# A change to a kernel

A Trainium2 kernel in raw Bass for eight cores. Each change is traced through the code before it is run; then its result is given, and at the end why.

## The inputs

From the reference program:

~~~python
kernel_name = 'mk_hybrid_d1_jaxref_1024_1b0abb'
~~~

The reference program's inputs, by name, type and shape, before any split over the cores:

~~~text
L0_attn_a_x: float32 [8, 2048, 1024]
L0_attn_a_Wq: float32 [1024, 1024]
L0_attn_a_Wk: float32 [1024, 1024]
L0_attn_a_Wv: float32 [1024, 1024]
L0_attn_a_Wo: float32 [1024, 1024]
L0_attn_a_bo: float32 [1024]
L0_attn_a_lambda_q1: float32 [64]
L0_attn_a_lambda_k1: float32 [64]
L0_attn_a_lambda_q2: float32 [64]
L0_attn_a_lambda_k2: float32 [64]
L0_attn_a_delta_gain: float32 [8]
L0_attn_a_cos_head_delta: float32 [8]
L0_attn_a_cos_logit_scale_raw: float32 []
L0_attn_a_subln_weight: float32 [128]
L0_attn_b_W_qkv: float32 [1024, 3072]
L0_attn_b_W_o: float32 [1024, 1024]
L0_ffn_kernel: float32 [1024, 1024]
L0_ffn_bias: float32 [1024]
L0_ffn_a: float32 [1024, 16]
L0_ffn_b: float32 [16, 1024]
~~~

## The kernel

This version passes the check below. Parts that the changes do not touch are left out, as marked.

~~~python
import contextlib
import math
import numpy as np
import concourse.bass as bass
import concourse.mybir as mybir
from concourse.bass_utils import run_bass_kernel_spmd
F32 = mybir.dt.float32
BF16 = mybir.dt.bfloat16
AX = mybir.AxisListType.X
OP = mybir.AluOpType
AF = mybir.ActivationFunctionType
N_CORES = 8
T = 2048
D = 1024
NCH = 8
QT = 512
NQT = T // QT
HA = 8
HB = 16
LAMBDA_INIT = 0.5
COS_MAX = 15.0
ALPHA = 0.5
RMS_EPS = 1e-5
LN_EPS = 1e-5
COS_EPS = 1e-6
EXPB_SHIFT = -4.0
MAGIC = 12582912.0
QA = 256
NKS = 8
E_RING = 4
G_RING = 3
S_RING = 3
EB_RING = 4
QB_RING = 3
T1_RING = (4, 3)
T2_RING = (2, 1)
VA = 129
VB = 65
NTB = T // 128
NUA = NQT * 2 * HA
NSA = NUA * NKS
def ap_of(t, offset, dims):
    return bass.AP(t.tensor if isinstance(t, bass.AP) else t, offset, dims)
def cols_bc(ap, n):
    return bass.AP(ap.tensor, ap.offset, [list(ap.ap[0]), list(ap.ap[1]), [0, n]])
def rows_bc(ap, n):
    return bass.AP(ap.tensor, ap.offset, [list(ap.ap[0]), [0, n], list(ap.ap[1])])
def col_bc(ap, n):
    return bass.AP(ap.tensor, ap.offset, [list(ap.ap[0]), [0, n]])
def every(ap, first, pitch, n):
    return bass.AP(ap.tensor, ap.offset + first, [list(ap.ap[0]), [pitch, n]])
def rows_of(dram, b, n=128):
    return ap_of(dram, b * n * D, [[D, n], [1, D]])
def blocks_of(ap, n):
    return bass.AP(ap.tensor, ap.offset, [list(ap.ap[0]), [128, n], [1, 128]])
def w_cols(dram, c0, n):
    return ap_of(dram, c0, [[D, 128], [128 * D, NCH], [1, n]])
def split(ap, n):
    m = ap.ap[1][1] // n
    return bass.AP(ap.tensor, ap.offset, [list(ap.ap[0]), [m, n], [1, m]])
def flat(ap):
    return bass.AP(ap.tensor, ap.offset, [list(ap.ap[0]), [1, ap.ap[1][1] * ap.ap[2][1]]])
def pair_of(ap):
    return bass.AP(ap.tensor, ap.offset, [list(ap.ap[0]), [VA, 2], [1, 128]])
def ring(n, i):
    return i % n, 16 * (i // n + 1)
# ... lines 67 to 70 left out
    def qk(kind, t, h):
        nonlocal g
        seq.append(("grp", kind, g, t, h, len(norms)))
        late.append(len(norms))
        norms.append((kind, g, t, h))
        g += 1
        if len(late) > 1:
            seq.append(("norm", late.pop(0)))
    def v(t, hf, tb):
        nonlocal g
        seq.append(("grp", "v", g, t, hf, tb))
        while late:
            seq.append(("norm", late.pop(0)))
        seq.append(("vout", g, t, hf, tb))
        g += 1
# ... lines 86 to 95 left out
        def next_v():
            t, hf, tb = todo.pop(0)
            v(t, hf, tb)
            if pair == 0 and hf == 1 and tb == 3:
                seq.extend(("dturn", 8 + 4 * t + i, g - 1) for i in range(4))
            if pair == 1:
                seq.append(("quant",))
# ... lines 103 to 127 left out
    def __init__(self):
        self.gens, self.calls, self.clock, self.credit, self.out = [], [], 0, 0.0, []
        self.n_ln = NTB
        self.group_bank, self.n_lora = [], 0
        self.banks = []
        self.turned, self.kept = set(), set()
        self.ln_at, self.f_at, self.l_at = {}, {}, {}
        self.made = set()
        self.o_at = {}
        self.turn_steps = 1
    def put(self, *label):
        self.out.append(label)
    def later(self, steps, fn):
        self.calls.append((self.clock + steps, fn))
# ... lines 142 to 145 left out
        for _, fn in due:
# ... lines 147 to 156 left out
    def take_bank(self):
        name, before = self.banks.pop(0)
        j = len(self.group_bank)
        self.group_bank.append((name, before))
        self.banks.append((name, j))
        return j
# ... lines 163 to 176 left out
    def layer_norm(self, b, second, then):
        i = self.n_ln
        self.n_ln += 1
        self.ln_at[b, second] = i
        self.put("ln_ag", b, i)
        def scale():
            self.put("ln_sc", b, i)
            self.later(4, apply)
        def apply():
            self.put("ln_ap", b, i, second)
            then(i)
        self.later(1, scale)
    def turn_ln(self, b, i):
        self.put("ln_turn", b, i)
        self.later(self.turn_steps, lambda: self.turned.add((b, i)))
# ... lines 192 to 216 left out
    def quant(self, pieces):
        for _ in range(pieces):
            self.put("quant")
            yield 0
    def prepare(self, pieces):
        for _ in range(pieces):
            self.put("prep")
            yield 0
# ... lines 225 to 243 left out
    def keep(self, b, i):
        self.put("xn3_st" if b // 4 == 2 else "xs_turn", b, i)
        self.kept.add(b)
# ... lines 247 to 263 left out
    def close(self, g, groups, first):
        e = groups[g - first]
        self.put("p_end", g)
        self.made.add(e)
        if e == ("k", NQT - 1, HA - 1):
            self.put("wo_load", g)
    def after_b(self, t):
        four = range(4 * t, 4 * t + 4)
        for b in four:
            yield from self.out_proj(b, False)
            self.layer_norm(b, "b2", lambda i, b=b: self.turn_ln(b, i))
        for b in four:
            yield from self.ffn(b, "b2", False)
            self.put("out_st", b)
            if b + 4 < NTB:
                self.put("xload", b + 4)
QUANT_PIECES = 71
PREP_PIECES = 34
QUANT_EARLY = 48
def project_order():
    def heads(kind, t):
        return [(kind, t, h) for h in range(HA)]
    def values(t):
        return [("v", t, hf, tb) for hf in range(2) for tb in range(4)]
    ahead = heads("k", 0) + heads("k", 1) + values(0) + heads("q", 0) + heads("q", 1)
    behind = [e for two in zip(values(1), heads("k", 2)) for e in two] + values(2) + heads("q", 2)
    return ahead, behind + heads("k", 3) + values(3) + heads("q", 3)
LAST_PAIR = 8
PACE_B = (4.2, 3, 3, 3.4)
# ... lines 293 to 295 left out
    def step(key, rate, cap):
        p.out = work.setdefault(key, [])
        p.step(rate, cap)
# ... lines 299 to 340 left out
def build_program():
# ... lines 342 to 345 left out
    def dram_in(name, shape):
        di[name] = nc.dram_tensor(name, list(shape), F32, kind="ExternalInput").ap()
# ... lines 348 to 364 left out
    d_out = nc.dram_tensor("out", [T, D], F32, kind="ExternalOutput").ap()
    d_x2t = nc.dram_tensor("x2", [T, D], F32, kind="Internal").ap()
    d_xn3 = nc.dram_tensor("xn3", [T, D], BF16, kind="Internal").ap()
    d_amax = nc.dram_tensor("amax", [128], F32, kind="Internal").ap()
    def sem(name):
        return base.enter_context(nc.semaphore(name))
    def sems(name, n):
        return [sem(f"{name}{i}") for i in range(n)]
    def sb(name, shape, dtype, stack=None):
        return (stack or base).enter_context(nc.sbuf_tensor(name, list(shape), dtype))
    def ps(name, stack, cols=QT):
        return stack.enter_context(nc.psum_tensor(name, [128, cols], F32))
    K = sb("K", (128, HA, T), BF16)
    V = sb("V", (128, 16, HB * VB), BF16)
    Q = sb("Q", (128, HA, T), BF16)
    wq = sb("wq", (128, NCH, D), BF16)
    x = sb("x", (128, 4, D), F32)
    xn = [sb(f"xn{i}", (128, NCH, QT), BF16) for i in range(2)]
    fab = sb("fab", (128, NCH, 16), BF16)
    cst = sb("cst", (128, 8), F32)
    wsc = sb("wsc", (128, 1), F32)
    lam = sb("lam", (128, 1), F32)
    gs = sb("gs", (128, HA), F32)
    cvec = sb("cvec", (128, HA), F32)
    lnc = sb("lnc", (128, HA), F32)
    c1e6 = sb("c1e6", (128, HA), F32)
    qscale = sb("qscale", (128, 2), F32)
    am = sb("am", (128, 160), F32)
    st = sb("st", (128, NTB, 18), F32)
    nident = sb("nident", (128, 128), BF16)
    Qn2 = sb("Qn", (128, 4, 128), BF16)
    Qn = [flat(Qn2[:, 2 * i:2 * i + 2, :]) for i in range(2)]
    lneps, lntiny, mhalf, shiftb, mone = (cst[:, i:i + 1] for i in range(5))
    s1 = contextlib.ExitStack()
    W3 = [sb(f"w3_{n}", (128, NCH, D), BF16, s1) for n in "qkv"]
    blk = sb("c_blk", (128, 128), BF16, s1)
    ident = sb("c_ident", (128, 128), BF16, s1)
    sc = sb("sc", (128, 400), F32, s1)
    sqb = [sb(f"sqb{i}", (128, QT), BF16, s1) for i in range(2)]
    rn = [sb(f"rn{i}", (128, QT), F32, s1) for i in range(2)]
    p1 = contextlib.ExitStack()
    pqk = [ps(f"pqk{i}", p1) for i in range(4)]
    pss = [ps(f"pss{i}", p1) for i in range(2)]
    pT = [ps(f"pT{i}", p1) for i in range(2)]
    p1.close()
    s1.close()
    s2 = contextlib.ExitStack()
    Wo = sb("Wo", (128, NCH, D), BF16, s2)
    fbb = sb("fbb", (128, D), BF16, s2)
    sel = sb("sel", (128, 128), BF16, s2)
    wkb0 = sb("wkb0", (128, NCH, D // 2), BF16, s2)
    lora = [sb(f"lora{i}", (128, 128), BF16, s2) for i in range(2)]
    s2a = contextlib.ExitStack()
    E = [sb(f"E{i}", (128, 2, 2, QA), BF16, s2a) for i in range(E_RING)]
    Sx = [sb(f"Sx{i}", (128, 2, 2 * QA), F32, s2a) for i in range(S_RING)]
    Gt = [sb(f"Gt{i}", (128, 2 * QA), BF16, s2a) for i in range(G_RING)]
    Yt = [sb(f"Yt{i}", (128, 2, 2 * VA), F32, s2a) for i in range(2)]
    z = sb("z", (128, 2, 128), F32, s2a)
    zz = sb("zz", (128, 2, 128), F32, s2a)
    yt = [sb(f"yt{i}", (128, 2, 128), BF16, s2a) for i in range(3)]
    cu = [sb(f"cu{i}", (128, 12), F32, s2a) for i in range(2)]
    s2a.close()
    qb = [sb(f"qb{i}", (128, QT), BF16, s2) for i in range(QB_RING)]
    qp = [sb(f"qp{i}", (128, QT), BF16, s2) for i in range(QB_RING)]
    perm = nident
    wvb = sb("wvb", (128, NCH, D), BF16, s2)
    Q0 = sb("Q0", (128, HA, QT), BF16, s2)
    ytb = [sb(f"ytb{i}", (128, 4, 128), BF16, s2) for i in range(2)] + [Qn2]
    tri = sb("c_tri", (128, 128), BF16, s2)
    rb = [sb(f"rb{i}", (128, 8), F32, s2) for i in range(2)]
    p2 = contextlib.ExitStack()
    pL = [ps(f"pL{i}", p2) for i in range(4)]
    pD = ps("pD", p2)
    pY = [ps(f"pY{i}", p2) for i in range(2)]
    pB = ps("pB", p2)
    p2.close()
    pS = [base.enter_context(nc.psum_tensor(f"pS{i}", [128, 2, QT], F32)) for i in range(2)]
    pBc = ps("pBc", base)
    pYb = [ps(f"pYb{i}", base) for i in range(2)]
    pBb = ps("pBb", base)
    bank_of = {"pB": pB[:, :], "pBb": pBb[:, :], "pBc": pBc[:, :]}
    for k in range(4):
        bank_of[f"pS{k}"] = pS[k // 2][:, k % 2, :]
    xm = [ap_of(xn[1][:, :, :], xn[1][:, :, :].offset + 1024 * i,
                [list(xn[1][:, :, :].ap[0]), [1, D]]) for i in range(4)]
    xnT = xn[0]
    Vb = V[:, :, :]
    Vf = V[:, :, :].bitcast(F32)
    def late_v(first):
        return ap_of(Vf, 8 * HB * VB // 2 + first, [list(Vf.ap[0]), [1, QT]])
    def q_tile(t):
        return Q[:, :, QT * t:QT * (t + 1)]
    EB = [xn[1][:, 2 * i:2 * i + 2, :] for i in range(EB_RING)]
    xb2 = [wvb[:, i, :] for i in range(4)]
    wk2 = [wkb0[:, :, :], q_tile(2)]
    wo2 = wk2
    xs = [q_tile(0), q_tile(1), K[:, :, QT * 3:QT * 4], xn[0][:, :, :]]
    Q2 = [Q0[:, :, :], q_tile(0), q_tile(1), q_tile(3)]
    cosb = [late_v(1024 * t) for t in range(2)] + [x[:, t, 0:QT] for t in range(2)]
    sinb = [late_v(1024 * t + QT) for t in range(2)] + [x[:, t, QT:2 * QT] for t in range(2)]
    early = [late_v(2048 + QT * i) for i in range(4)]
    late_ro = [x[:, 2 + i // 2, QT * (i % 2):QT * (i % 2 + 1)] for i in range(4)]
    Kf = K[:, :, :].bitcast(F32)
    def t1_of(n, t):
        return split(early[n % 4] if t < 2 else late_ro[n % 3], 2)
    def t2_of(n, t):
        return Kf[:, 4 + 2 * (n % 2):6 + 2 * (n % 2), QT:QT + QT // 2] if t < 2 else split(late_ro[3], 2)
    def heads_of_v(b, pitch, n, h0, nh):
        ap = V[:, b, :]
        return bass.AP(ap.tensor, ap.offset + pitch * h0, [list(ap.ap[0]), [pitch, nh], [1, n]])
    seq1, norms, n_grp1 = order_one()
    blocks = [(t, c, j) for t in range(NQT) for c in range(HB // 2) for j in range(4 * t + 4)]
    NB = len(blocks)
# ... lines 478 to 488 left out
    def turned(g):
        n = qk_no[groups2[g]]
        return pYb[n % 2][:, :] if g < len(ahead) else qp[n % QB_RING][:, :]
    def bank2(g):
        if g < len(ahead):
            return bank_of[f"pS{g % 4}"]
        return (pBb, pBc)[g % 2][:, :]
    def qa_unit(u):
        t, qs, h = u // (2 * HA), u // HA % 2, u % HA
        return h, slice(QT * t + QA * qs, QT * t + QA * (qs + 1))
    def on_pe(s):
        return s % 2 == 1
    def q_lo(t, j):
        return max(0, 128 * j - QT * t)
    def ln_rows(second, b):
        if second == "a2":
            return xm[b % 2]
        if second == "a3":
            return xm[2 + b % 2]
        return xb2[b % 4]
    d_x, d_w = sems("d_x", 4), sems("d_w", 6)
    d_c, d_sc, d_fa, d_fk, d_am = (sem(n) for n in ("d_c", "d_sc", "d_fa", "d_fk", "d_am"))
    d_nid, d_tri, d_wo = sem("d_nid"), sem("d_tri"), sem("d_wo")
    d_t1, d_yn, d_xt, d_x3 = sems("d_t1", 4), sems("d_yn", 4), sems("d_xt", 4), sems("d_x3", 4)
    d_x2, d_xs, d_yb, d_xb, d_out_s = (sems(n, 4) for n in ("d_x2", "d_xs", "d_yb", "d_xb", "d_out"))
    consts, ln_ag, ln_rs, ln_ap = (sem(n) for n in ("consts", "ln_ag", "ln_rs", "ln_ap"))
    turn_a, turn_v, t_act, t_ve = (sem(n) for n in ("turn_a", "turn_v", "t_act", "t_ve"))
    grp, evac, sq, ss, lnd, rs = (sem(n) for n in ("grp", "evac", "sq", "ss", "lnd", "rs"))
    sc_v, sc_a, lnc_a = sem("sc_v"), sem("sc_a"), sem("lnc_a")
    v_own, p_own = sem("v_own"), sem("p_own")
    qz, qz_r = sem("qz"), sem("qz_r")
    nid_v, z_po, wo_v, rows_v = (sem(n) for n in ("nid_v", "z_po", "wo_v", "rows_v"))
    qn, s_d, s_g, s_l, s_s, s_a, s_p, s_e, s_y = (
        sem(n) for n in ("qn", "s_d", "s_g", "s_l", "s_s", "s_a", "s_p", "s_e", "s_y"))
    yev, zz_po, rms_v, yt_po = (sem(n) for n in ("yev", "zz_po", "rms_v", "yt_po"))
    bg_mm, bg_ev = sem("bg_mm"), sem("bg_ev")
    g3, qb_a, p_ev, ro_w, ro_po = (sem(n) for n in ("g3", "qb_a", "p_ev", "ro_w", "ro_po"))
    pm3, d_perm, d_cs, d_qp = sem("pm3"), sem("d_perm"), sems("d_cs", 4), sems("d_qp", QB_RING)
    def qp_landed(n):
        return 64 * len(range(n, n_pm - 1, -QB_RING))
    vone, wo_po = sem("vone"), sem("wo_po")
    b_s, b_e, b_m, b_y, b_n, b_yt = (sem(n) for n in ("b_s", "b_e", "b_m", "b_y", "b_n", "b_yt"))
    def x_landed(b, stage):
        return 16 * (b // 4 + 1) + {"one": 0, "a": 64, "b": 128}[stage]
    def tensor_program(pe):
        def wait_turned(t):
            if t < 2:
                pe.wait_ge(t_act, 4 * t + 4)
                pe.wait_ge(t_ve, 4 * t + 4)
            else:
                for i in range(4):
                    pe.wait_ge(d_t1[i], 16 * (t - 1))
# ... lines 541 to 543 left out
        for e in seq1:
            if e[0] == "turn":
                b = e[1]
                pe.wait_ge(ln_ap, b + 1)
                for k in range(2):
                    if b:
                        pe.wait_ge((t_act, t_ve)[k], b)
                    for c in range(4):
                        col = 128 * (4 * k + c)
                        m = pe.matmul(pT[k][:, 128 * c:128 * (c + 1)], wq[:, b % 8, col:col + 128],
                                      ident[:, :], start=True, stop=True)
                    m.then_inc((turn_a, turn_v)[k], 1)
            elif e[0] == "grp":
# ... lines 557 to 559 left out
                i_w = {"q": 0, "k": 2, "v": 4}[kind] + (p if kind == "v" else p // 4)
                if i_w not in seen_w:
                    seen_w.add(i_w)
                    pe.wait_ge(d_w[i_w], 16)
                if t not in seen_t:
                    seen_t.add(t)
                    wait_turned(t)
                for c in range(NCH):
# ... lines 568 to 574 left out
            elif e[0] == "norm":
# ... lines 576 to 579 left out
                pe.matmul(pss[n % 2][:, :], blk[:, :], sqb[n % 2][:, :], start=True,
                          stop=True).then_inc(ss, 1)
        def background(label):
            kind = label[0]
# ... lines 584 to 591 left out
            def wait_bank():
                if before == "tanh":
                    pe.wait_ge(s_g, NSA)
                elif before == "exp":
                    pe.wait_ge(b_e, NB)
                elif before == "proj":
                    pe.wait_ge(p_ev, len(groups2))
                elif before is not None:
                    pe.wait_ge(bg_ev, before + 1)
# ... lines 601 to 623 left out
            elif kind == "o_bias":
                _, b, hf, _ = label
                if b == 0 and hf == 0:
                    pe.wait_ge(z_po, 1)
                    pe.wait_ge(d_fk, 160)
                pe.matmul(bank, sel[:, :], fbb[:, 512 * hf:512 * (hf + 1)], start=False,
                          stop=True).then_inc(bg_mm, 1)
            elif kind == "l_mm":
                _, b, c, _ = label
                if c == 0:
                    if b == 0 and not second:
                        pe.wait_ge(qz, 8)
                    if second:
# ... lines 637 to 642 left out
                if c == NCH - 1:
                    m.then_inc(bg_mm, 1)
            elif kind == "f_mm":
                _, b, hf, c, _ = label
                if c == 0:
                    wait_bank()
                pe.matmul(bank, xnT[:, c, 128 * (b % 4):128 * (b % 4 + 1)],
                          wq[:, c, 512 * hf:512 * (hf + 1)], start=c == 0, stop=False)
            else:
                _, b, hf, _ = label
                k, jl = l_at["b" if second else "a", b]
                pe.wait_ge(bg_ev, jl + 1)
                pe.matmul(bank, lora[k % 2][:, :], fbb[:, 512 * hf:512 * (hf + 1)], start=False,
                          stop=True).then_inc(bg_mm, 1)
        def step_l(s):
            h, qsl = qa_unit(s // NKS)
            if s >= 2:
                pe.wait_ge(s_s, s - 1)
                if on_pe(s):
                    pe.wait_ge(s_p, (s - 2) // 2 + 1)
            for jj in range(2):
                j = 2 * (s % NKS) + jj
                js, cs = slice(128 * j, 128 * (j + 1)), slice(QA * jj, QA * (jj + 1))
                pe.matmul(pL[2 * (s % 2)][:, cs], K[0:64, h, js], Q[0:64, h, qsl], start=True,
                          stop=True, tile_position=(0, 0))
                m = pe.matmul(pL[2 * (s % 2) + 1][:, cs], K[64:128, h, js], Q[64:128, h, qsl],
                              start=jj == 0 or not on_pe(s), stop=not on_pe(s),
                              tile_position=(64, 0), skip_group_check=on_pe(s))
            m.then_inc(s_l, 1)
        def step_a(s):
            pe.wait_ge(s_g, s + 1)
            pe.matmul(pL[2 * (s % 2) + 1][:, :], nident[:, :], Gt[s % G_RING][:, :], start=False,
                      stop=True, skip_group_check=True).then_inc(s_a, 1)
        def step_d(s):
            u = s // NKS
            h, _ = qa_unit(u)
            if s:
                pe.wait_ge(s_g, s)
            if s % NKS == 0:
                pe.wait_ge(qn, u + 1)
            for jj in range(2):
                j = 2 * (s % NKS) + jj
                m = pe.matmul(pD[:, QA * jj:QA * (jj + 1)], K[:, h, 128 * j:128 * (j + 1)],
                              Qn[u % 2], start=True, stop=True)
            m.then_inc(s_d, 1)
        def step_y(s):
            u, k = s // NKS, s % NKS
            h, _ = qa_unit(u)
            pe.wait_ge(s_e, s + 1)
            if k == 0 and u:
                pe.wait_ge(yev, 2 * u)
            for jj in range(2):
                for sg in range(2):
                    for b in range(2):
                        m = pe.matmul(pY[sg][:, VA * b:VA * (b + 1)],
                                      E[s % E_RING][:, sg, jj, 128 * b:128 * (b + 1)],
                                      V[:, 2 * k + jj, VA * h:VA * (h + 1)],
                                      start=k == 0 and jj == 0 and b == 0,
                                      stop=k == NKS - 1 and jj == 1, skip_group_check=True)
            m.then_inc(s_y, 1)
        in_b = [0]
        pe.wait_ge(evac, n_grp1)
        pe.wait_ge(d_fa, 16)
        pe.wait_ge(nid_v, 1)
        for s in range(-3, NSA + NKS):
            u, k = (s - NKS) // NKS, s % NKS
            if u < 0 or k == 0 or k >= 3:
                if 0 <= s - 1 < NSA:
                    step_y(s - 1)
# ... lines 712 to 717 left out
            if 0 <= s + 2 < NSA:
                step_l(s + 2)
            if 0 <= s + 1 < NSA and on_pe(s + 1):
                step_a(s + 1)
            for label in work.get(("a", s), ()):
                background(label)
        def project(g, c0, c1):
            e = groups2[g]
            kind, t = e[0], e[1]
            if c0 == 0:
                if g < 4:
                    pe.wait_ge(s_e, NSA)
                elif g < len(ahead):
                    pe.wait_ge(p_ev, g - 3)
# ... lines 732 to 758 left out
        def exchange(g):
# ... lines 760 to 768 left out
            else:
                pe.wait_ge(ro_w, n - 1)
            pe.matmul(turned(g), perm[:, :], qb[n % QB_RING][:, :], start=True, stop=True).then_inc(pm3, 1)
        for g in range(len(ahead)):
            project(g, 0, NCH)
# ... lines 774 to 782 left out
        def step_bs(s):
# ... lines 784 to 794 left out
            pe.matmul(pS[s % 2][:, 1, q0:QT], K[64:128, c, js], Q2[t][64:128, c, qsl], start=True,
                      stop=True, tile_position=(64, 0)).then_inc(b_s, 1)
        masked = [0]
        def step_by(s):
# ... lines 799 to 801 left out
            pe.wait_ge(b_e, s + 1)
            if 128 * j >= QT * t:
                masked[0] += 1
                pe.wait_ge(b_m, masked[0])
            for b in range(q_lo(t, j) // 128, 4):
# ... lines 807 to 811 left out
                for hd in range(2):
                    h = 2 * c + hd
                    c0 = 130 * (b % 2) + VB * hd
                    m = pe.matmul(pYb[k][:, c0:c0 + VB], e[:, hd, 128 * b:128 * (b + 1)],
                                  V[:, j, VB * h:VB * (h + 1)],
                                  start=j == 0 and b % 2 == 0 and hd == 0, stop=j == 4 * t + b,
                                  skip_group_check=True)
            m.then_inc(b_y, 1)
        in_b[0] = 1
        pe.wait_ge(ro_w, qk_no["q", 0, HA - 1] + 1)
        pe.wait_ge(vone, 1)
        for s in range(-2, NB + 5):
            first = s >= 2 and s - 2 < NB and blocks[s - 2][2] == 0
            if 0 <= s - 2 < NB and not first:
                step_by(s - 2)
            for label in work.get(("b", s), ()):
                background(label)
            if 0 <= s + 2 < NB:
                step_bs(s + 2)
            if first:
                step_by(s - 2)
        for i in range(n_late["end_b"]):
            for label in work["end_b", i]:
                background(label)
    def vector_program(ve):
        own = [0]
        def mark(inst):
            inst.then_inc(v_own, 1)
            own[0] += 1
        ve.memset(bass.AP(Vb.tensor, Vb.offset + 128, [list(Vb.ap[0]), [HB * VB, 16], [VA, HA]]), 1.0)
        ve.memset(lneps, LN_EPS)
        ve.memset(lntiny, 1e-30)
        ve.memset(mhalf, -0.5)
        ve.memset(shiftb, EXPB_SHIFT)
        ve.memset(mone, -1.0).then_inc(consts, 1)
        def ln_stats(b, hf):
            mark(ve.bn_stats(st[:, b, 6 * hf:6 * hf + 6], x[:, b % 4, 512 * hf:512 * (hf + 1)]))
        def ln_aggr(b):
            ve.wait_ge(v_own, own[0])
            ve.bn_aggr(st[:, b, 12:14], st[:, b, 0:12]).then_inc(ln_ag, 1)
        def quantize():
            for _ in range(8):
                yield
            for hf in range(2):
                ve.wait_ge(d_fk, 16 * (hf + 1))
                for i in range(4):
                    m = ve.reduce_max(am[:, 4 * hf + i:4 * hf + i + 1], x[:, i, :], AX,
                                      apply_absolute_value=True)
                    if hf == 0 and i == 3:
                        m.then_inc(qz_r, 1)
# ... lines 862 to 878 left out
            for hf in (1, 0):
# ... lines 880 to 883 left out
                for i in range(4):
                    mark(ve.tensor_scalar(x[:, i, :], x[:, i, :], qscale[:, 1:2], MAGIC, OP.mult, OP.add))
                    yield
                    ve.wait_ge(v_own, own[0])
# ... lines 888 to 895 left out
        def scalars():
# ... lines 897 to 908 left out
            ve.tensor_scalar(sc[:, 280:288], sc[:, 256:264], sc[:, 272:273], None,
                             OP.subtract).then_inc(sc_v, 1)
            ve.wait_ge(sc_a, 1)
            mark(ve.scalar_tensor_tensor(lam[:, :], sc[:, 290:291], LAMBDA_INIT, sc[:, 291:292], OP.add,
# ... lines 913 to 924 left out
        for e in seq1:
# ... lines 926 to 931 left out
            elif e[0] == "apply":
# ... lines 933 to 937 left out
                ve.tensor_scalar(wq[:, b % 8, :], x[:, b % 4, :], st[:, b, 12:13], st[:, b, 14:15],
                                 OP.subtract, OP.mult).then_inc(ln_ap, 1)
            elif e[0] == "turn":
                b = e[1]
# ... lines 942 to 955 left out
            elif e[0] == "vout":
                _, g, t, hf, tb = e
                ve.wait_ge(grp, g + 1)
                ve.tensor_copy(heads_of_v(4 * t + tb, VA, 128, 4 * hf, 4),
                               split(pqk[g % 4][:, :], 4)).then_inc(evac, 1)
        def prepare():
            for hf in range(2):
# ... lines 963 to 983 left out
            ve.wait_ge(v_own, own[0])
            ve.tensor_tensor(fbb[64:65, :], x[64:65, 0, :], fbb[64:65, :], OP.subtract).then_inc(rows_v, 1)
            yield
            yield
        prep = prepare()
        def background(label):
# ... lines 990 to 998 left out
            elif kind in ("o_add", "o_stat", "l_cp", "f_add", "f_stat"):
# ... lines 1000 to 1002 left out
                if kind in ("o_add", "f_add"):
                    cols = slice(512 * label[2], 512 * (label[2] + 1))
                    ve.wait_ge(bg_mm, j + 1)
                    if kind == "o_add":
                        if label[2] == 0:
                            ve.wait_ge(d_x[b % 4], x_landed(b, stage))
                        ve.tensor_tensor(x[:, b % 4, cols], bank, x[:, b % 4, cols],
                                         OP.add).then_inc(bg_ev, 1)
                    else:
                        ve.scalar_tensor_tensor(x[:, b % 4, cols], bank, qscale[:, 0:1],
                                                x[:, b % 4, cols], OP.mult, OP.add).then_inc(bg_ev, 1)
                elif kind == "l_cp":
                    k, _ = l_at[stage, b]
# ... lines 1016 to 1022 left out
            elif kind == "ln_ap":
# ... lines 1024 to 1032 left out
                        ve.wait_ge(d_fk, 160)
                    else:
                        ve.wait_ge(d_x3[(b - 2) % 4], 16 * ((b - 2) // 4 + 1))
                elif b >= 4:
                    ve.wait_ge(d_xb[b % 4], 16 * (b // 4))
                else:
                    ve.wait_ge(g3, len(groups2))
                ve.tensor_scalar(ln_rows(second, b), x[:, b % 4, :], st[:, b, 12:13], st[:, b, 15:16],
                                 OP.subtract, OP.mult).then_inc(ln_ap, 1)
        def step_s(s):
            ve.wait_ge(s_l, s + 1)
            ve.wait_ge(s_g, s + 1)
            if s >= S_RING:
                ve.wait_ge(s_e, s - S_RING + 1)
            sx, gt = Sx[s % S_RING], Gt[s % G_RING]
            m = ve.tensor_tensor(sx[:, 0, :], pL[2 * (s % 2)][:, :], gt[:, :], OP.add)
            if not on_pe(s):
                m = ve.tensor_tensor(sx[:, 1, :], pL[2 * (s % 2) + 1][:, :], gt[:, :], OP.subtract)
            m.then_inc(s_s, 1)
        def y_out(u, sg):
            if sg == 0:
                ve.wait_ge(s_y, NKS * (u + 1))
                if u >= 2:
                    ve.wait_ge(yt_po, u - 1)
            ve.tensor_copy(Yt[u % 2][:, sg, :], pY[sg][:, 0:2 * VA]).then_inc(yev, 1)
        def y_rms(u):
            ve.wait_ge(zz_po, u + 1)
            ve.reduce_sum(cu[u % 2][:, 6:8], zz[:, :, :], AX).then_inc(rms_v, 1)
        in_b = [0]
        ve.wait_ge(d_nid, 16)
        ve.tensor_scalar(nident[:, :], nident[:, :], -1.0, None, OP.mult).then_inc(nid_v, 1)
        for s in range(-3, NSA + NKS):
            u, k = (s - NKS) // NKS, s % NKS
            if u >= 0 and k == 1:
                y_out(u, 1)
# ... lines 1068 to 1075 left out
        def project(g):
            e = groups2[g]
            t = e[1]
            if e[0] == "v":
# ... lines 1080 to 1082 left out
                ve.tensor_copy(heads_of_v(4 * t + e[3], VB, 64, 8 * e[2], 8),
                               split(bank2(g), 8)).then_inc(p_ev, 1)
                return
            n = qk_no[e]
# ... lines 1087 to 1093 left out
            ve.wait_ge(d_cs[t], 32)
            ve.tensor_tensor(t1_of(n, t), split(bank2(g), 2), split(cosb[t], 2), OP.mult).then_inc(p_ev, 1)
        def turn_sines(g):
            e = groups2[g]
# ... lines 1098 to 1106 left out
            if n >= ring_t2:
                ve.wait_ge(ro_po, n - ring_t2 + 1)
            ve.tensor_tensor(t2_of(n, t), split(turned(g), 2), split(sinb[t], 2), OP.mult).then_inc(ro_w, 1)
        ve.wait_ge(s_y, NSA)
        for g in range(len(ahead)):
            project(g)
# ... lines 1113 to 1123 left out
        def mask(s):
            t, c, j = blocks[s]
            q0 = q_lo(t, j)
            e = EB[s % EB_RING]
            ve.wait_ge(b_e, s + 1)
            ve.tensor_tensor(e[:, :, q0:q0 + 128], e[:, :, q0:q0 + 128], rows_bc(tri[:, :], 2),
                             OP.mult).then_inc(b_m, 1)
        def norm_b(i, s):
            ve.wait_ge(b_y, s + 1)
            if i >= 3:
                ve.wait_ge(d_yb[(i - 3) % 4], 16 * ((i - 3) // 4 + 1))
            for k in range(2):
                y = pYb[k][:, 0:4 * VB]
                mark(ve.reciprocal(rb[i % 2][:, 4 * k:4 * k + 4], every(y, 64, VB, 4)))
                ve.wait_ge(v_own, own[0])
                ve.tensor_tensor(split(flat(ytb[i % 3][:, 2 * k:2 * k + 2, :]), 4),
                                 bass.AP(y.tensor, y.offset, [list(y.ap[0]), [VB, 4], [1, 64]]),
                                 cols_bc(rb[i % 2][:, 4 * k:4 * k + 4], 64), OP.mult).then_inc(b_n, 1)
# ... lines 1142 to 1153 left out
    def scalar_program(ac):
        ac.wait_ge(consts, 1)
        ac.preload_act_table_set("natural_log_exp_and_others")
        for e in seq1:
# ... lines 1158 to 1162 left out
            elif e[0] == "scalars":
                ac.preload_act_table_set("exp_and_others")
                ac.wait_ge(sc_v, 1)
                ac.activation(sc[:, 290:292], sc[:, 270:272], AF.Exp)
                ac.activation(sc[:, 300:308], sc[:, 280:288], AF.Tanh)
                ac.activation(sc[:, 308:309], sc[:, 264:265], AF.Exp, scale=-1.0).then_inc(sc_a, 1)
                ac.wait_ge(sc_v, 2)
                ac.preload_act_table_set("natural_log_exp_and_others")
                ac.activation(lnc[:, :], cvec[:, :], AF.Ln, bias=lntiny).then_inc(lnc_a, 1)
                ac.wait_ge(lnc_a, 1)
            elif e[0] == "grp" and e[1] != "v":
# ... lines 1174 to 1178 left out
            elif e[0] == "norm":
# ... lines 1180 to 1182 left out
                if n >= 2:
                    ac.wait_ge(evac, norms[n - 2][1] + 1)
                ac.activation(rn[n % 2][:, :], pss[n % 2][:, :], AF.Ln, bias=lntiny).then_inc(lnd, 1)
                ac.wait_ge(lnd, n + 1)
                if kind == "q":
                    ac.activation(rn[n % 2][:, :], rn[n % 2][:, :], AF.Exp, scale=-0.5,
                                  bias=lnc[:, h:h + 1]).then_inc(rs, 1)
                else:
                    ac.activation(rn[n % 2][:, :], rn[n % 2][:, :], AF.Exp, scale=-0.5).then_inc(rs, 1)
        ac.wait_ge(evac, n_grp1)
        ac.preload_act_table_set("exp_and_others")
        for s in range(-3, NSA):
            r = s + 2
            if 0 <= r < NSA:
                ac.wait_ge(s_d, r + 1)
                if r >= G_RING:
                    ac.wait_ge(s_s, r - G_RING + 1)
                    if on_pe(r - G_RING):
                        ac.wait_ge(s_a, (r - G_RING) // 2 + 1)
                ac.activation(Gt[r % G_RING][:, :], pD[:, :], AF.Tanh).then_inc(s_g, 1)
            if s < 0:
                continue
            e = E[s % E_RING]
            if s >= E_RING:
                ac.wait_ge(s_y, s - E_RING + 1)
            if on_pe(s):
                ac.wait_ge(s_a, s // 2 + 1)
                ac.activation(e[:, 1, :, :], pL[2 * (s % 2) + 1][:, :], AF.Exp).then_inc(s_p, 1)
                ac.wait_ge(s_s, s + 1)
                ac.activation(e[:, 0, :, :], Sx[s % S_RING][:, 0, :], AF.Exp).then_inc(s_e, 1)
            else:
                ac.wait_ge(s_s, s + 1)
                ac.activation(e[:, :, :, :], Sx[s % S_RING][:, :, :], AF.Exp).then_inc(s_e, 1)
        def project(g):
            e = groups2[g]
            if e[0] == "v":
                return
            n = qk_no[e]
            ac.wait_ge(g3, g + 1)
            if n >= QB_RING:
                if n - QB_RING < n_pm:
                    ac.wait_ge(pm3, n - QB_RING + 1)
                else:
                    ac.wait_ge(d_qp[n % QB_RING], qp_landed(n - QB_RING))
            ac.activation(qb[n % QB_RING][:, :], bank2(g), AF.Copy).then_inc(qb_a, 1)
        ac.wait_ge(s_y, NSA)
        for g in range(len(ahead)):
            project(g)
# ... lines 1231 to 1233 left out
        for s in range(NB):
# ... lines 1235 to 1239 left out
            else:
                ac.wait_ge((d_xt, d_x3)[s // 2][2 + s % 2], 64)
            ac.activation(EB[s % EB_RING][:, :, q0:QT], pS[s % 2][:, :, q0:QT], AF.Exp, scale=0.125,
                          bias=EXPB_SHIFT).then_inc(b_e, 1)
            for label in work.get(("b", s), ()):
                if label[0] == "p_ev":
                    project(label[1])
    def gpsimd_program(po):
        own = [0]
        def done(inst):
            inst.then_inc(p_own, 1)
            own[0] += 1
            po.wait_ge(p_own, own[0])
        po.dma_start(out=blk[:, :], in_=di["blk"]).then_inc(d_c, 16)
        po.dma_start(out=ident[:, :], in_=di["ident"]).then_inc(d_c, 16)
# ... lines 1255 to 1258 left out
        po.dma_start(out=fab[:, :, :], in_=ap_of(di["fa"], 0, [[16, 128], [2048, NCH], [1, 16]])
                     ).then_inc(d_fa, 16)
        po.dma_start(out=nident[:, :], in_=di["ident"]).then_inc(d_nid, 16)
        po.wait_ge(consts, 1)
        for e in seq1:
            if e[0] == "stats":
                b = e[1]
                po.wait_ge(ln_ag, b + 1)
                done(po.tensor_scalar(st[:, b, 14:15], st[:, b, 13:14], LN_EPS, None, OP.add))
                po.tensor_tensor(st[:, b, 14:15], st[:, b, 14:15], mhalf, OP.pow).then_inc(ln_rs, 1)
        in_b = [0]
        def make_qn(u):
            h, qsl = qa_unit(u)
            if u >= 2:
                po.wait_ge(s_d, NKS * (u - 1))
            po.tensor_tensor(Qn[u % 2], Q[:, h, qsl], col_bc(gs[:, h:h + 1], QA),
                             OP.mult).then_inc(qn, 1)
        def y_scale(u):
            y, c = Yt[u % 2], cu[u % 2]
            r1, r2 = (every(y[:, i, :], 128, VA, 2) for i in range(2))
            po.wait_ge(yev, 2 * u + 2)
            if u:
                po.wait_ge(yt_po, u)
            po.tensor_tensor(c[:, 0:2], r2, col_bc(mone, 2), OP.pow)
            done(po.tensor_tensor(c[:, 4:6], r1, r1, OP.mult))
            po.tensor_tensor(c[:, 2:4], r1, c[:, 0:2], OP.mult)
            done(po.tensor_scalar(c[:, 4:6], c[:, 4:6], 128.0 * RMS_EPS, None, OP.mult))
            done(po.tensor_scalar(c[:, 2:4], c[:, 2:4], lam[:, 0:1], None, OP.mult))
            y1, y2 = (pair_of(y[:, sg, :]) for sg in range(2))
            done(po.tensor_tensor(z[:, :, :], y2, cols_bc(c[:, 2:4], 128), OP.mult))
            done(po.tensor_tensor(z[:, :, :], z[:, :, :], y1, OP.add))
            po.tensor_tensor(zz[:, :, :], z[:, :, :], z[:, :, :], OP.mult).then_inc(zz_po, 1)
        def y_rms(u):
            c = cu[u % 2]
            po.wait_ge(rms_v, u + 1)
            done(po.tensor_tensor(c[:, 6:8], c[:, 6:8], c[:, 4:6], OP.add))
            done(po.tensor_tensor(c[:, 8:10], c[:, 6:8], col_bc(mhalf, 2), OP.pow))
            if u >= 3:
                k, v = ring(4, u - 3)
                po.wait_ge(d_yn[k], v)
            po.tensor_tensor(yt[u % 3][:, :, :], z[:, :, :], cols_bc(c[:, 8:10], 128),
                             OP.mult).then_inc(yt_po, 1)
        def background(label):
            kind = label[0]
            if kind == "ln_sc":
                _, b, i = label
                po.wait_ge(ln_ag, i + 1)
                done(po.tensor_scalar(st[:, b, 14:15], st[:, b, 13:14], LN_EPS, None, OP.add))
                po.tensor_tensor(st[:, b, 15:16], st[:, b, 14:15], mhalf, OP.pow).then_inc(ln_rs, 1)
            elif kind == "wk_load":
                po.wait_ge(bg_mm, label[1] + 1)
                po.dma_start(out=q_tile(2), in_=w_cols(di["WkB"], 512, 512)).then_inc(d_w[3], 16)
            elif kind == "wo_load":
                po.wait_ge(g3, k3_last + 1)
                for hf in range(2):
                    po.dma_start(out=wo2[hf], in_=w_cols(di["WoB"], 512 * hf, 512)).then_inc(d_wo, 16)
            elif kind == "p_end":
                add(label[1])
            elif kind == "wq_load":
                po.wait_ge(bg_mm, label[1] + 1)
                for hf in range(2):
                    po.dma_start(out=Wo[:, :, 512 * hf:512 * (hf + 1)],
                                 in_=w_cols(di["WqB"], 512 * hf, 512)).then_inc(d_w[hf], 16)
        po.wait_ge(evac, 3)
        make_qn(0)
        make_qn(1)
        po.wait_ge(evac, n_grp1)
        for ap, val in ((lora[0][0:96, :], 1.0), (lora[0][96:128, :], 0.0), (lora[1][0:96, :], 1.0),
                        (lora[1][96:128, :], 0.0), (sel[0:96, :], 0.0), (sel[96:128, :], 1.0)):
            done(po.memset(ap, val))
        po.memset(fbb[:, :], 0.0).then_inc(z_po, 1)
        po.dma_start(out=wkb0[:, :, :], in_=w_cols(di["WkB"], 0, 512)).then_inc(d_w[2], 16)
        for s in range(-3, NSA + NKS):
            u, k = (s - NKS) // NKS, s % NKS
            if s == NSA:
                po.wait_ge(s_y, NSA)
                po.wait_ge(s_s, NSA)
                po.wait_ge(s_e, NSA)
                po.dma_start(out=perm[:, :], in_=di["perm"]).then_inc(d_perm, 16)
                po.memset(every(Vb, 64, VB, 8 * HB), 1.0).then_inc(vone, 1)
            if u >= 0 and k == 1:
                y_scale(u)
            for label in work.get(("a", s), ()):
                background(label)
            if u >= 0 and k == 4:
                y_rms(u)
            if s == NSA + 5:
                for hf in range(2):
                    po.dma_start(out=wvb[:, :, 512 * hf:512 * (hf + 1)],
                                 in_=w_cols(di["WvB"], 512 * hf, 512)).then_inc(d_w[4 + hf], 16)
            if s >= 0 and k == 5 and s // NKS + 2 < NUA:
                make_qn(s // NKS + 2)
        def add(g):
            e = groups2[g]
            if e[0] == "v":
                return
            kind, t, h = e
            n = qk_no[e]
            if e == ("q", 0, 0):
                for i in range(4):
                    po.wait_ge(d_yn[i], 16 * (NUA // 4))
                po.dma_start(out=tri[:, :], in_=di["tri"]).then_inc(d_tri, 16)
            po.wait_ge(ro_w, n + 1)
            dst = K[:, h, QT * t:QT * (t + 1)] if kind == "k" else Q2[t][:, h, :]
            po.tensor_tensor(split(dst, 2), t1_of(n, t), t2_of(n, t), OP.add).then_inc(ro_po, 1)
            if e == ("q", 1, HA - 1):
                po.wait_ge(ro_po, n + 1)
                po.memset(every(Vb, 8 * HB * VB + 64, VB, 8 * HB), 1.0).then_inc(vone, 1)
        for g in range(len(ahead)):
            if g >= 2:
                add(g - 2)
            for label in work.get(("k", g), ()):
                background(label)
        for g in (len(ahead) - 2, len(ahead) - 1):
            add(g)
        for i in range(n_late["end_k"]):
            for label in work["end_k", i]:
# ... lines 1376 to 1383 left out
    def sync_program(sy):
        def load_x(dram, b):
            sy.dma_start(out=x[:, b % 4, :], in_=rows_of(dram, b)).then_inc(d_x[b % 4], 16)
        def bcast(dst, name, n):
            sy.dma_start(out=dst, in_=ap_of(di[name], 0, [[0, 128], [1, n]])).then_inc(d_sc, 16)
# ... lines 1389 to 1398 left out
        def load_fker(hf):
            sy.dma_start(out=x[:, :, :], in_=ap_of(di["fker"], 4 * hf * 128 * D,
                                                   [[D, 128], [128 * D, 4], [1, D]])).then_inc(d_fk, 16)
# ... lines 1402 to 1421 left out
        for e in seq1:
# ... lines 1423 to 1425 left out
            elif e[0] == "dturn":
# ... lines 1427 to 1433 left out
                sy.dma_start(out=xn[t % 2][:, :, 128 * tb:128 * (tb + 1)], in_=wq[:, b % 8, :],
                             transpose=True).then_inc(d_t1[k], 16)
            elif e[0] == "quant":
                next(quant, None)
# ... lines 1438 to 1462 left out
        def background(label):
# ... lines 1464 to 1481 left out
            elif kind == "ln_turn":
# ... lines 1483 to 1490 left out
                sy.dma_start(out=xnT[:, :, 128 * (b % 4):128 * (b % 4 + 1)], in_=src,
                             transpose=True).then_inc(turns[b % 4], 16)
            elif kind == "x2_st":
                sy.wait_ge(bg_ev, f_at["a", b, 1] + 1)
# ... lines 1495 to 1497 left out
            elif kind == "xs_turn":
# ... lines 1499 to 1503 left out
                sy.dma_start(out=xs[b // 4][:, :, 128 * (b % 4):128 * (b % 4 + 1)], in_=ln_rows("a3", b),
                             transpose=True).then_inc(d_x3[b % 4], 16)
                sy.wait_ge(d_x2[b % 4], 16 * (b // 4 + 1))
            elif kind == "p_ev":
# ... lines 1508 to 1519 left out
        def load_rope(t):
            for dst, name in ((cosb[t], "cosb"), (sinb[t], "sinbs")):
                sy.dma_start(out=dst, in_=ap_of(di[name], QT * t, [[T, 128], [1, QT]])).then_inc(d_cs[t], 16)
        for s in range(-3, NSA + NKS):
            u, k = (s - NKS) // NKS, s % NKS
            if s == NSA:
                sy.wait_ge(s_y, NSA)
                load_rope(0)
                load_rope(1)
            for label in work.get(("a", s), ()):
                background(label)
            if u >= 0 and k == 6:
# ... lines 1532 to 1537 left out
                sy.dma_start(out=blocks_of(Q[:, h, qsl], 2),
                             in_=ap_of(y, y.offset, [list(y.ap[0]), [1, QA]]),
                             transpose=True).then_inc(d_yn[i], 16)
        def load_xs(i):
            sy.wait_ge(d_x3[i], 48)
            sy.dma_start(out=xs[2][:, :, 128 * i:128 * (i + 1)], in_=rows_of(d_xn3, 8 + i),
                         transpose=True).then_inc(d_xs[i], 16)
        def swap(g):
            e = groups2[g]
            if e[0] == "v":
                return
            n = qk_no[e]
            k = n % QB_RING
            sy.wait_ge(qb_a, n + 1)
            if n - QB_RING >= n_pm:
                sy.wait_ge(ro_w, n - QB_RING + 1)
            for r in range(0, 128, 32):
                sy.dma_start(out=qp[k][r:r + 32, :], in_=qb[k][r ^ 32:(r ^ 32) + 32, :]).then_inc(d_qp[k], 16)
# ... lines 1556 to 1568 left out
        for s in range(-2, NB + 5):
            if 0 <= s - 2 < NB:
                t, c, j = blocks[s - 2]
                if j == 4 * t + 3:
# ... lines 1573 to 1577 left out
                    sy.dma_start(out=blocks_of(Q2[t][:, c, :], 4),
                                 in_=flat(ytb[i % 3][:, :, :]), transpose=True).then_inc(d_yb[k], 16)
            for label in work.get(("b", s), ()):
                background(label)
# ... lines 1582 to 1594 left out
def _host_prep(inputs):
    f = np.float32
    def rows(w):
        return np.ascontiguousarray(w.reshape(NCH, 128, D))
    x = np.asarray(inputs["L0_attn_a_x"], f)
# ... lines 1600 to 1624 left out
    com["cosb"] = np.ascontiguousarray(np.tile(cos_, (4, 1)))
    sin_block = np.concatenate([-sin_, sin_], axis=0)
    com["sinbs"] = np.ascontiguousarray(np.tile(sin_block, (2, 1)))
# ... lines 1628 to 1640 left out
def kernel(**inputs):
    in_maps = _host_prep(inputs)
    nc = build_program()
    res = run_bass_kernel_spmd(nc, in_maps, core_ids=list(range(N_CORES)))
    outs = []
    for i in range(N_CORES):
        o = np.asarray(res.results[i]["out"])
        outs.append(o.reshape(T, D))
    return np.ascontiguousarray(np.stack(outs)).astype(np.float32)
~~~

## The check

Each version is built for the chip and then run in the instruction-level simulator with its race detector on. The run must end, and the outputs must be finite and agree with the reference within bounds. A version can fail by a data race, a semaphore race, a deadlock, NaN or inf, wrong values, a read of memory that it has not written, or a refusal by the build. The simulator fills memory that was never written with NaN and refuses most reads of bytes that still belong to an earlier tile.

## Change 1, to the kernel above

~~~diff
--- before.py
+++ after.py
@@ -394,7 +394,7 @@
     nident = sb("nident", (128, 128), BF16)
     Qn2 = sb("Qn", (128, 4, 128), BF16)
     Qn = [flat(Qn2[:, 2 * i:2 * i + 2, :]) for i in range(2)]
-    lneps, lntiny, mhalf, shiftb, mone = (cst[:, i:i + 1] for i in range(5))
+    lneps, lntiny, mhalf, shiftb, mone, upper, lower = (cst[:, i:i + 1] for i in range(7))
     s1 = contextlib.ExitStack()
     W3 = [sb(f"w3_{n}", (128, NCH, D), BF16, s1) for n in "qkv"]
     blk = sb("c_blk", (128, 128), BF16, s1)
@@ -423,6 +423,7 @@
     zz = sb("zz", (128, 2, 128), F32, s2a)
     yt = [sb(f"yt{i}", (128, 2, 128), BF16, s2a) for i in range(3)]
     cu = [sb(f"cu{i}", (128, 12), F32, s2a) for i in range(2)]
+    Qz = [sb(f"Qz{i}", (128, 2, QA), BF16, s2a) for i in range(2)]
     s2a.close()
     qb = [sb(f"qb{i}", (128, QT), BF16, s2) for i in range(QB_RING)]
     qp = [sb(f"qp{i}", (128, QT), BF16, s2) for i in range(QB_RING)]
@@ -518,8 +519,8 @@
     v_own, p_own = sem("v_own"), sem("p_own")
     qz, qz_r = sem("qz"), sem("qz_r")
     nid_v, z_po, wo_v, rows_v = (sem(n) for n in ("nid_v", "z_po", "wo_v", "rows_v"))
-    qn, s_d, s_g, s_l, s_s, s_a, s_p, s_e, s_y = (
-        sem(n) for n in ("qn", "s_d", "s_g", "s_l", "s_s", "s_a", "s_p", "s_e", "s_y"))
+    qn, qw, s_d, s_g, s_l, s_s, s_a, s_p, s_e, s_y = (
+        sem(n) for n in ("qn", "qw", "s_d", "s_g", "s_l", "s_s", "s_a", "s_p", "s_e", "s_y"))
     yev, zz_po, rms_v, yt_po = (sem(n) for n in ("yev", "zz_po", "rms_v", "yt_po"))
     bg_mm, bg_ev = sem("bg_mm"), sem("bg_ev")
     g3, qb_a, p_ev, ro_w, ro_po = (sem(n) for n in ("g3", "qb_a", "p_ev", "ro_w", "ro_po"))
@@ -655,19 +656,20 @@
                 pe.matmul(bank, lora[k % 2][:, :], fbb[:, 512 * hf:512 * (hf + 1)], start=False,
                           stop=True).then_inc(bg_mm, 1)
         def step_l(s):
-            h, qsl = qa_unit(s // NKS)
+            h, _ = qa_unit(s // NKS)
             if s >= 2:
                 pe.wait_ge(s_s, s - 1)
                 if on_pe(s):
                     pe.wait_ge(s_p, (s - 2) // 2 + 1)
+            if s % NKS == 0:
+                pe.wait_ge(qw, s // NKS + 1)
             for jj in range(2):
                 j = 2 * (s % NKS) + jj
-                js, cs = slice(128 * j, 128 * (j + 1)), slice(QA * jj, QA * (jj + 1))
-                pe.matmul(pL[2 * (s % 2)][:, cs], K[0:64, h, js], Q[0:64, h, qsl], start=True,
-                          stop=True, tile_position=(0, 0))
-                m = pe.matmul(pL[2 * (s % 2) + 1][:, cs], K[64:128, h, js], Q[64:128, h, qsl],
+                keys, cs = K[:, h, 128 * j:128 * (j + 1)], slice(QA * jj, QA * (jj + 1))
+                pe.matmul(pL[2 * (s % 2)][:, cs], keys, Qz[s // NKS % 2][:, 0, :], start=True, stop=True)
+                m = pe.matmul(pL[2 * (s % 2) + 1][:, cs], keys, Qz[s // NKS % 2][:, 1, :],
                               start=jj == 0 or not on_pe(s), stop=not on_pe(s),
-                              tile_position=(64, 0), skip_group_check=on_pe(s))
+                              skip_group_check=on_pe(s))
             m.then_inc(s_l, 1)
         def step_a(s):
             pe.wait_ge(s_g, s + 1)
@@ -839,6 +841,9 @@
             inst.then_inc(v_own, 1)
             own[0] += 1
         ve.memset(bass.AP(Vb.tensor, Vb.offset + 128, [list(Vb.ap[0]), [HB * VB, 16], [VA, HA]]), 1.0)
+        for rows, val in ((slice(0, 64), 1.0), (slice(64, 128), 0.0)):
+            ve.memset(cst[rows, 5:6], val)
+            ve.memset(cst[rows, 6:7], 1.0 - val)
         ve.memset(lneps, LN_EPS)
         ve.memset(lntiny, 1e-30)
         ve.memset(mhalf, -0.5)
@@ -1273,6 +1278,12 @@
                 po.wait_ge(s_d, NKS * (u - 1))
             po.tensor_tensor(Qn[u % 2], Q[:, h, qsl], col_bc(gs[:, h:h + 1], QA),
                              OP.mult).then_inc(qn, 1)
+        def make_qw(u):
+            h, qsl = qa_unit(u)
+            if u >= 2:
+                po.wait_ge(s_l, NKS * (u - 1))
+            po.tensor_tensor(Qz[u % 2][:, 0, :], Q[:, h, qsl], col_bc(upper, QA), OP.mult)
+            po.tensor_tensor(Qz[u % 2][:, 1, :], Q[:, h, qsl], col_bc(lower, QA), OP.mult).then_inc(qw, 1)
         def y_scale(u):
             y, c = Yt[u % 2], cu[u % 2]
             r1, r2 = (every(y[:, i, :], 128, VA, 2) for i in range(2))
@@ -1323,6 +1334,8 @@
         make_qn(0)
         make_qn(1)
         po.wait_ge(evac, n_grp1)
+        make_qw(0)
+        make_qw(1)
         for ap, val in ((lora[0][0:96, :], 1.0), (lora[0][96:128, :], 0.0), (lora[1][0:96, :], 1.0),
                         (lora[1][96:128, :], 0.0), (sel[0:96, :], 0.0), (sel[96:128, :], 1.0)):
             done(po.memset(ap, val))
@@ -1348,6 +1361,7 @@
                                  in_=w_cols(di["WvB"], 512 * hf, 512)).then_inc(d_w[4 + hf], 16)
             if s >= 0 and k == 5 and s // NKS + 2 < NUA:
                 make_qn(s // NKS + 2)
+                make_qw(s // NKS + 2)
         def add(g):
             e = groups2[g]
             if e[0] == "v":
~~~

### Trace

1. The diff, hunk by hunk.
   - `cst` columns 5 and 6 get the names `upper` and `lower`.
   - Two `Qz` buffers (128, 2, 256) BF16 are added last in `s2a`.
   - Semaphore `qw` is added.
   - `step_l` waits on `qw` at each unit start. It multiplies all 128 rows of `K` by `Qz[u % 2][:, 0 or 1, :]` and drops `tile_position`. Its `pL` outputs and flags are otherwise unchanged.
   - Vector memsets fill the two masks by partition half.
   - Pool gets `make_qw(u)`, with a wait on `s_l`.
   - Pool calls it for u = 0 and 1 after the `evac` wait.
   - Pool calls it for u + 2 at k == 5, after `make_qn`.

2. Masks. `cst` is (128, 8), so columns 5 and 6 exist. For rows 0-63, `upper` = 1.0 and `lower` = 0.0. For rows 64-127, `upper` = 0.0 and `lower` = 1.0. All four memsets precede `ve.memset(mone, -1.0).then_inc(consts, 1)` on the same engine. The Trainium skill's PSUM page states that the VectorE queue is strict FIFO and that an engine-attached update fires on completion. Pool runs `po.wait_ge(consts, 1)` before its `seq1` loop, hence before any `make_qw`. Both columns are fully written before their first read.

3. Arithmetic. Each old pair multiplied `K[0:64]` by `Q[0:64]`, and `K[64:128]` by `Q[64:128]`. The new first product has rows 64-127 of its moving operand at zero, so its sum is over rows 0-63. The second is the mirror case. Multiplying a BF16 value by 1.0 and storing BF16 is exact, and finite `K` times zero adds nothing. The shapes are lhsT [128, 128] and rhs [128, 256], giving output [128, 256] in half of one 2 KiB bank: legal.

4. Accumulation flags. For even s, each `jj` has start and stop true, on columns 0-255 then 256-511. The second start clears bits, not data, so the first half survives. For odd s, `jj == 0` starts and clears the bank, and `jj == 1` has start false on columns whose bits are clear, so it overwrites. `step_a` then adds over all 512 columns with start false, and every bit is set. The output partitions are 0-127 in all cases. The sums stay as intended.

5. Space, in bytes per partition.
   - Base: K 32768, V 33280, Q 32768, wq 16384, x 16384, xn 16384, fab 256, small columns 176, am 640, st 1152, nident 256, Qn 1024. Sum 151472.
   - Fixed part of `s2`: 16384 + 2048 + 256 + 8192 + 512 = 27392.
   - Old `s2a`: E 8192, Sx 12288, Gt 3072, Yt 4128, z and zz 2048, yt 1536, cu 96. Sum 31360; with `Qz` 33408.
   - What follows `s2a.close()`: qb and qp 6144, wvb 16384, Q0 8192, ytb 2048, tri 256, rb 64. Sum 33088.
   - The peak moves from 211952 to 212272, against about 208 KiB (about 212,800), so about 500 bytes remain. Rounding each small tensor to 64 bytes adds under 400. `s1` ends at 151472 + 57408 = 208880. It fits, though lines 342-345 are left out and could hold a small allocation.

6. Aliasing. `Qz` lies at offset 31360-33408 of the `s2a` region. Does it overlap anything live? `s1` ends at offset 57408 past the base, and `Qz` begins at 27392 + 31360 = 58752, so phase 1 is clear. The overlay covers the end of `ytb[0]` (30720-31744), `ytb[1]` (31744-32768), `tri` (to 33024) and `rb`.
   - `tri` is loaded in `add` for ("q", 0, 0), after Pool's `po.wait_ge(s_y, NSA)` at s == NSA.
   - `ytb` and `rb` are written in `norm_b`, after Vector's `ve.wait_ge(s_y, NSA)`.
   - The last `step_y` follows every `step_l` on TensorE, whose matmuls complete in program order, so `s_y` = NSA covers every `Qz` read. The reads were behind `qw`, so the `Qz` writes are covered too.
   - The new tenants are fully written before use: both `k` halves of `ytb`, the whole of `tri`, and `rb` columns 0-3 and 4-7.

7. `Qz` ring, read after write. NUA = 64. `step_l(0)` runs at s = -2 and waits `qw` >= 1, from `make_qw(0)`. `step_l(8)` waits 2; a middle unit u = 30 waits 31 at step 240; the last, step 504, waits 64. `make_qw` runs for 0, 1 and then 2 to 63, once each, so the count reaches 64. Only the second multiply increments. Does that cover the first? GpSimdE is strict FIFO per core, and completion needs all eight cores, so each core has finished its share of the first multiply. The consumer waits on the semaphore.

8. `Qz` ring, write after read. `make_qw(u)` waits `s_l` >= 8(u - 1). For u = 2 that is 8, meaning steps 0-7, all of unit 0's reads of slot 0. For u = 63 it is 496, meaning steps through 495, the end of unit 61. The increment is on the last matmul of each step. The slot is free exactly then.

9. Reads of `Q`. The first two calls follow `po.wait_ge(evac, n_grp1)`, so every projection has been evacuated. The y transpose later overwrites `Q[:, h, qsl]` of a finished unit only. Its data comes from `yt`, which Pool writes after its own `make_qw` of that unit, with a completed chain qw, PE, s_y, yev, yt_po. The waits at lines 1532-1537 are left out, but the transpose has to follow `yt`. `wk_load` and `xs_turn` overwrite `Q` tiles later; Pool's read precedes, through `qw`, the PE steps that formerly did the reading, so any order covering those steps covers Pool.

10. Deadlock question. For unit u, Pool calls `make_qw(u)` at its s = 8(u - 2) + 5 = 8u - 11. PE first needs it at s = 8u - 2. The `s_l` value needed comes from `step_l(8u - 9)`, issued at PE s = 8u - 11, before the blocking point. Pool's preceding work there is `y_rms(u - 3)`, which depends on `s_y` = 8(u - 2), from `step_y(8u - 17)` at about s = 8u - 16; the Vector steps around it need, among others, earlier `step_l`. `make_qn(u)` just before needs `s_d` = 8(u - 1), from steps up to 8u - 9. The placement of `step_d` is in left-out lines 712-717, yet `step_d(8u)` already waits `qn` from the same Pool spot. No cycle appears. At start-up, Pool's first two `make_qw` need only `evac` and `consts`.

11. Operand legality. Pool reads BF16 `Q` and an FP32 broadcast column, and writes BF16 in SBUF; PSUM is not touched. The memsets start at partitions 0 and 64. The semaphore count is near 117 of the 256 on the core, of which some are reserved. `qw` has one incrementing engine and only rising waits.

12. Weighing. No fault was reached. The riskiest new access is Pool's rewrite of `Qz[u % 2]` while TensorE may still read unit u - 2, closed by `po.wait_ge(s_l, NKS * (u - 1))`. The remaining doubt is the about 500 bytes of space. The forecast is that the version passes.

Verdict before the run: it passes the check (chance of passing: 89 in 100).

### Result

The version passed the check. It also gave the right result on a Trainium2 chip.

## Why change 1 passed

A near version failed with a data race:

~~~text
PsumBankConflict: PSUM bank conflict (core 0): PE WRITE(pL1) and the earlier DVE READ(pL1) both use PSUM bank 2, partitions 0-31, and nothing orders them: the earlier instruction is DVE instruction #222 and engine PE is only synchronized with DVE instructions through #221.
Prior Instruction I-17410 : DVE TensorTensor out=[dt.float32@Sx1_set:[[1024, 128], [1, 512]]] in=[dt.float32@pL1_set:[[1024, 128], [512, 2], [1, 256]], dt.bfloat16@Gt1_set:[[512, 128], [1, 512]]] op=AluOpType.add  update:S[s_s]++1
[cut]
~~~

From that version to this one (the hunks that bear on the fault; one other is left out):

~~~diff
--- before.py
+++ after.py
@@ -435,5 +435,5 @@
     rb = [sb(f"rb{i}", (128, 8), F32, s2) for i in range(2)]
     p2 = contextlib.ExitStack()
-    pL = [p2.enter_context(nc.psum_tensor(f"pL{i}", [128, 2, QT], F32)) for i in range(2)]
+    pL = [ps(f"pL{i}", p2) for i in range(4)]
     pD = ps("pD", p2)
     pY = [ps(f"pY{i}", p2) for i in range(2)]
@@ -666,15 +666,14 @@
             for jj in range(2):
                 j = 2 * (s % NKS) + jj
-                m = pe.matmul(pL[s % 2][:, jj, :], K[:, h, 128 * j:128 * (j + 1)],
-                              flat(Qz[s // NKS % 2][:, :, :]), start=True, stop=not on_pe(s),
+                keys, cs = K[:, h, 128 * j:128 * (j + 1)], slice(QA * jj, QA * (jj + 1))
+                pe.matmul(pL[2 * (s % 2)][:, cs], keys, Qz[s // NKS % 2][:, 0, :], start=True, stop=True)
+                m = pe.matmul(pL[2 * (s % 2) + 1][:, cs], keys, Qz[s // NKS % 2][:, 1, :],
+                              start=jj == 0 or not on_pe(s), stop=not on_pe(s),
                               skip_group_check=on_pe(s))
             m.then_inc(s_l, 1)
         def step_a(s):
             pe.wait_ge(s_g, s + 1)
-            for jj in range(2):
-                m = pe.matmul(pL[s % 2][:, jj, QA:2 * QA], nident[:, :],
-                              Gt[s % G_RING][:, QA * jj:QA * (jj + 1)], start=False, stop=True,
-                              skip_group_check=True)
-            m.then_inc(s_a, 1)
+            pe.matmul(pL[2 * (s % 2) + 1][:, :], nident[:, :], Gt[s % G_RING][:, :], start=False,
+                      stop=True, skip_group_check=True).then_inc(s_a, 1)
         def step_d(s):
             u = s // NKS
@@ -1052,8 +1051,7 @@
                 ve.wait_ge(s_e, s - S_RING + 1)
             sx, gt = Sx[s % S_RING], Gt[s % G_RING]
-            m = ve.tensor_tensor(split(sx[:, 0, :], 2), pL[s % 2][:, :, 0:QA], split(gt[:, :], 2), OP.add)
+            m = ve.tensor_tensor(sx[:, 0, :], pL[2 * (s % 2)][:, :], gt[:, :], OP.add)
             if not on_pe(s):
-                m = ve.tensor_tensor(split(sx[:, 1, :], 2), pL[s % 2][:, :, QA:2 * QA],
-                                     split(gt[:, :], 2), OP.subtract)
+                m = ve.tensor_tensor(sx[:, 1, :], pL[2 * (s % 2) + 1][:, :], gt[:, :], OP.subtract)
             m.then_inc(s_s, 1)
         def y_out(u, sg):
~~~

The easiest break is PSUM sharing on odd steps. There `step_a(s)` waits only for `s_g`, and `step_s(s)` waits for `s_l`, `s_g` and the `s_e` of step s - 3, so nothing orders PE's added term against Vector's read. They must use different banks.

In the passing version the first product goes to `pL[2 * (s % 2)]` and the second to `pL[2 * (s % 2) + 1]`, one bank each. `step_a` writes only the second. On odd steps `if not on_pe(s)` keeps Vector to the first.

The near version put both products of one `jj` in a single 512-column output, `pL[s % 2][:, jj, :]`. Each bank then held both products. Vector read columns 0 to 255 of both banks while `step_a` wrote columns from `QA` up.

The message names that read: `Sx1`, `Gt1`, add, updating `s_s`. The unnamed PE write can only be `step_a` of the same step: only `step_l` and `step_a` write `pL`, the read itself waits for `step_l(s)` through `s_l`, and `step_l(s + 2)` waits for that read through `s_s`. Disjoint columns do not help. The PSUM skill page has accesses of one bank and quadrant collide whatever the address, and the message reports a bank conflict on partitions 0-31.

The trace in hindsight. No step failed on the outcome, but none tested two engines in one `pL` bank. Step 1 only says the "`pL` outputs and flags" are "otherwise unchanged", and step 12 ranks the `Qz` ring as riskiest. Step 4's "For odd s ... `jj == 1` has start false" holds only for the second bank; the first has `start=True` at both `jj`. The counts in steps 5, 7, 8, 10 and 11 recount correctly: 212272 bytes, `s_l` 496, 117 semaphores. The build settles the doubt about space of step 5. The pass shows no deadlock in that run, though step 10 had the placement of `step_d` left out, and no reported race where step 9 leaned on left-out waits.

To carry over. When matmuls feeding one PSUM group are regrouped, list for each bank which engine writes and reads it at the same step, and look for a wait between every such pair; disjoint columns of one bank are not enough.
